# A change to a kernel

A Trainium2 kernel in raw Bass. Each change is traced through the code before it is run; then its result is given, and at the end why.

## The inputs

From the reference program:

~~~python
kernel_name = 'mk_gnn_ffn_d2_gnn_r8_52bdd5'
~~~

The reference program's inputs, by name, type and shape:

~~~text
x: float32 [6250, 256]
src: int32 [200000]
dst: int32 [200000]
edge_type_8: int32 [200000]
L0_gnn_weight: float32 [8, 256, 256]
L0_gnn_h_bias: float32 [256]
L0_gnn_loop_weight: float32 [256, 256]
L0_ffn_W_gat: float32 [256, 16]
L0_ffn_att_src: float32 [4, 4]
L0_ffn_att_dst: float32 [4, 4]
L0_ffn_b_gat: float32 [16]
L0_ffn_ln_gamma: float32 [16]
L0_ffn_ln_beta: float32 [16]
L0_ffn_W1: float32 [4, 256, 512]
L0_ffn_b1: float32 [4, 512]
L0_ffn_W2: float32 [4, 512, 256]
L0_ffn_b2: float32 [4, 256]
L0_ffn_edge_index: int32 [2, 131072]
L1_gnn_W_self: float32 [256, 256]
L1_gnn_W_neigh: float32 [256, 256]
L1_ffn_W_fx: float32 [256, 512]
L1_ffn_b_fx: float32 [512]
L1_ffn_W_x: float32 [256, 512]
L1_ffn_b_x: float32 [512]
L1_ffn_W_slice: float32 [64, 64]
L1_ffn_b_slice: float32 [64]
L1_ffn_W_q: float32 [64, 64]
L1_ffn_W_k: float32 [64, 64]
L1_ffn_W_v: float32 [64, 64]
L1_ffn_W_out: float32 [512, 256]
L1_ffn_b_out: float32 [256]
L1_ffn_temperature: float32 [1, 8, 1, 1]
~~~

## The kernel

This version passes the check below. Parts that the changes do not touch are left out, as marked.

~~~python
from contextlib import ExitStack
import concourse.bass as bass
from concourse import mybir
F32 = mybir.dt.float32
I32 = mybir.dt.int32
BF16 = mybir.dt.bfloat16
F16 = mybir.dt.float16
F32R = mybir.dt.float32r
ALU = mybir.AluOpType
ACT = mybir.ActivationFunctionType
AX_X = mybir.AxisListType.X
P = 128
D = 256
# ... lines 14 to 16 left out
NP = NW * P
LAST = N - (NW - 1) * P
RELS = 8
FILLED = 9
E = 200000
GROUP = 8
BODY = 16
RING = 24
NT = -(-E // (P * BODY)) * BODY
NG = NT // GROUP
GROWS = 98
RANGED = 17
EARLY = 528
EGROUP = 4
EGROUPS = EARLY // EGROUP
EROWS = EGROUPS // 2
# ... lines 33 to 39 stand in the diff
GE = 131072
GT = GE // P
LOGE, LOGF = 17, 10
FLAT = 1 << LOGF
TURN = 8
GITEMS = -(-(GT + NW) // TURN) * TURN
GROUND = -(-GITEMS // P)
# ... lines 47 to 50 left out
KEYBIT = 0x40000000
HALFW = 25
STEP = 12
PARTS = 3
DENSE = 8
DWINDOWS = (1, 1, 2, 3, 3, 4, 5, 5)
DSTEPS = (16, 8, 8, 8, 8, 8)
DWIDE = max(DWINDOWS)
LOGD = 14
DTILES = 1 << LOGD - 7
DGROUPS = DTILES // 2
DPARTS = (1 << LOGD) // FLAT
DLOWS = (DENSE << LOGD) // (GROUP * P)
HEADS, EXPERTS = 4, 4
HE = HEADS * EXPERTS
SRCW = HE + HEADS
DSTW = 2 * HEADS
FF = 512
NB = FF // P
ACCW = D + 1
BANK = 512
NOWHERE = 8191
# ... lines 73 to 77 left out
SH, SD, SG = 8, 64, 64
# ... lines 79 to 82 left out
def wait_if(eng, sem, value):
    if not isinstance(value, int) or value > 0:
        eng.wait_ge(sem, value)
class Named:
    pass
class Phase(ExitStack):
# ... lines 89 to 91 left out
    def semaphore(self, name):
# ... lines 93 to 106 left out
        self.eng, self.sem, self.n = eng, sem, 0
    def did(self, instruction):
        instruction.then_inc(self.sem, 1)
        self.n += 1
    def settled(self):
        self.eng.wait_ge(self.sem, self.n)
# ... lines 113 to 115 left out
        sem = lambda name: ctx.semaphore(name)
        sb = lambda name, shape, dt=F32: ctx.enter_context(nc.sbuf_tensor(name, shape, dt))
# ... lines 118 to 121 left out
        counted = sem("c_counted")
# ... lines 123 to 134 left out
        esrc = sb("c_esrc", [P, NT], I32)
# ... lines 136 to 152 left out
        highest = sb("c_highest", [GROWS, 2])
        low = sb("c_low", [GROWS, 2])
# ... lines 155 to 341 left out
        self.v, self.at = v, 0
    def turn(self):
        self.at = 1 - self.at
# ... lines 345 to 347 left out
    source, target = cut(keys[order.at]), cut(keys[1 - order.at])
# ... lines 349 to 354 left out
def rising_stage(eng, keys, order, reach):
    v = order.v
    cut = lambda t: t[:, :].rearrange("p (a o c) -> p a o c", o=2, c=reach)
    source, target = cut(keys[order.at]), cut(keys[1 - order.at])
# ... lines 359 to 369 left out
TABLE_FIRST = 1
TALLIED = GT // GROUP
def table_asked():
    asked, at = [], 3 + LOGF * (LOGF - 1) // 2 + LOGF
    for k in range(LOGF + 1, LOGE + 1):
        asked += [at, at + 3 + k - 7]
        at += 3 + k - 7 + 10
    return asked
def relation_table(nc, b, m):
    OUTS = RELS * D // BANK + 1
    BANKS = 3
    BLOCKS = FLAT // P
    SIDE = BLOCKS // 2
    DIRECT = 2
    HELD = 3
# ... lines 385 to 394 stand in the diff
        pb = lambda name: ctx.enter_context(nc.psum_tensor(name, [P, BANK], F32))
        xw = [sb(f"r_xw{s}", [P, D]) for s in range(HELD)]
        xt = [sb(f"r_xt{s}", [P, KH, P]) for s in range(2)]
        stage = [sb(f"r_stage{s}", [P, RELS * D]) for s in range(2)]
        keys = [sb(f"r_keys{s}", [P, FLAT]) for s in range(2)]
# ... lines 400 to 406 left out
        onehot = [sb(f"r_onehot{s}", [P, P]) for s in range(RING)]
        away = [sb(f"r_away{s}", [P, P]) for s in range(2)]
        turned = pb("r_turned")
        flipped = [pb(f"r_flipped{s}") for s in range(2)]
        product = [pb(f"r_product{c}") for c in range(BANKS)]
        sums = [pb(f"r_sums{s}") for s in range(2)]
        keyed = sem("r_keyed")
# ... lines 414 to 416 left out
        copied = sem("r_copied")
        multiplied = sem("r_multiplied")
        evacuated = sem("r_evacuated")
        stored = [sem(f"r_stored{s}") for s in range(2)]
        zeroed = sem("r_zeroed")
        sorting = sem("r_sorting")
# ... lines 423 to 426 left out
        gathered = [sem(f"r_gathered{s}") for s in range(RING)]
        parted = sem("r_parted")
        matched = [sem(f"r_matched{s}") for s in range(2)]
        summed = sem("r_summed")
        added = sem("r_added")
# ... lines 432 to 436 left out
        def _(eng):
# ... lines 438 to 453 left out
            eng.dma_start(b.sorted[GT:GT + 1, :], guard[:, :]).then_inc(kept, 16)
            eng.wait_ge(kept, 48)
            eng.wait_ge(stored[0], 16 * (NW // 2 + 1))
            eng.wait_ge(stored[1], 16 * (NW // 2))
        @block.gpsimd
        def _(eng):
            eng.iota(digits[:, 0, :], pattern=[[1, P]], base=0, channel_multiplier=0).then_inc(numbered, 1)
            eng.iota(odd[:, 0:1], pattern=[[0, 1]], base=0, channel_multiplier=1).then_inc(numbered, 1)
            eng.memset(ring[:, :, D:ACCW], 1.0).then_inc(numbered, 1)
# ... lines 463 to 474 stand in the diff
            order = Sorted(v)
            def sort():
                step = 0
                eng.wait_ge(keyed, 32)
# ... lines 479 to 575 left out
                v.settled()
                assert order.at == flipped_from(TABLE_FLIPS)
# ... lines 578 to 596 stand in the diff
            for t in range(0, RING, 2):
                match(t)
            eng.wait_ge(b.written, 16 * RUNS)
            eng.wait_ge(transposed, DIRECT)
            eng.memset(b.x[:, :, :], 0.0).then_inc(zeroed, 1)
            for _ in range(TABLE_FIRST):
# ... lines 603 to 619 stand in the diff
            def turn(w):
                wait_if(eng, copied, w)
                if w < DIRECT:
                    source = b.x[:, w, :]
                else:
                    eng.wait_ge(brought[w % HELD], 16 * ((w - DIRECT) // HELD + 1))
                    source = xw[w % HELD][:, :]
# ... lines 627 to 649 left out
            def flip(n):
                eng.wait_ge(asked, n + 1)
                for side in range(2):
                    for q in range(SIDE):
                        at = (side * SIDE + q) * P
# ... lines 655 to 659 left out
            for w in range(NW):
                eng.wait_ge(copied, w + 1)
                if w + 1 < NW:
                    turn(w + 1)
                for c in range(OUTS):
                    multiply(w, c)
                    for t in tiles_at(step_of(w, c), 0):
# ... lines 667 to 673 stand in the diff
            def copy(w):
                eng.wait_ge(transposed, w + 1)
                wait_if(eng, multiplied, (w - 1) * OUTS)
                eng.activation(xt[w % 2][:, :, :].rearrange("p k n -> p (k n)"), turned[:, 0:D],
                               ACT.Copy).then_inc(copied, 1)
            def evacuate(w, c):
                n = OUTS * w + c
                eng.wait_ge(multiplied, n + 1)
                if c == 0:
                    wait_if(eng, stored[w % 2], 16 * (w // 2))
                if c < OUTS - 1:
                    eng.activation(stage[w % 2][:, c * BANK:(c + 1) * BANK], product[n % BANKS][:, :],
                                   ACT.Copy).then_inc(evacuated, 1)
                else:
                    eng.activation(b.acc[:, w, 0:D], product[n % BANKS][:, 0:D], ACT.Copy).then_inc(evacuated, 1)
# ... lines 689 to 695 stand in the diff
                               scale=-1.0).then_inc(matched[1], 1)
            copy(0)
            for t in range(1, RING - 1, 2):
                match(t)
            for w in range(NW):
                if w + 1 < NW:
                    copy(w + 1)
                for c in range(OUTS):
                    evacuate(w, c)
# ... lines 705 to 711 stand in the diff
    asked, at = [], 2
    for n in stages:
        at += n
        asked.append(at - 1)
        at += 1 if at % 2 == 0 else 2
    return asked
SORTED_BY = [1 + LOGF * (LOGF - 1) // 2 + LOGF] + [n for k in range(LOGF + 1, LOGD + 1) for n in (k - 6, 7)] + [3]
ASKED = turned_after(SORTED_BY)
BLOCKS = FLAT // P
def relation_sums(nc, b, m, table):
    ONEHOTS = 12
    RING = 19
    SIGNS = 12
    LEAD = 8
# ... lines 726 to 743 stand in the diff
        ring = sb("e1_ring", [P, RING, ACCW])
        onehot = [sb(f"e1_onehot{s}", [P, P]) for s in range(ONEHOTS)]
        sums = [ctx.enter_context(nc.psum_tensor(f"e1_sums{s}", [P, BANK], F32)) for s in range(SUMS)]
        source = sb("d_source", [P, FLAT], I32)
        target = sb("d_target", [P, FLAT], I32)
        held = sb("d_held", [P, FLAT])
        spare = sb("d_spare", [P, KH * RELS * P])
        near = spare[:, 0:FLAT]
        turned = spare[:, :].rearrange("p (k n) -> p k n", k=KH)
        half = sb("d_half", [P, FLAT // 2])
        keys = [ctx.enter_context(nc.psum_tensor(f"d_keys{s}", [P, FLAT], F32)) for s in range(2)]
# ... lines 755 to 759 left out
        oddsign = sb("d_oddsign", [P, 1])
        pick = sb("d_pick", [P, 2, P])
# ... lines 762 to 767 stand in the diff
        highest = sb("d_highest", [P, DENSE], I32)
        window = sb("d_window", [P, DENSE], I32)
        over = sb("d_over", [P, DENSE])
        origin = sb("d_origin", [P, DENSE])
# ... lines 772 to 777 stand in the diff
        tallied = sem("k_tallied")
        emptied = sem("k_emptied")
        flipped = sem("e1_flipped")
# ... lines 781 to 783 left out
        restored = sem("e1_restored")
        offset = sem("e1_offset")
        biased = sem("e1_biased")
        counted = sem("e1_counted")
        cleared = sem("e1_cleared")
        gathered = [sem(f"e1_gathered{s}") for s in range(RING)]
        matched = sem("e1_matched")
        summed = sem("e1_summed")
        added = sem("e1_added")
        keyed = sem("d_keyed")
# ... lines 794 to 796 left out
        ordered = sem("d_ordered")
        asked = sem("d_asked")
# ... lines 799 to 814 stand in the diff
            eng.wait_ge(known, 2)
            eng.dma_start(m["scr_ddst"], held[:, :]).then_inc(stored, 16)
# ... lines 817 to 822 stand in the diff
            def pair(side, reach):
                cut = lambda x: x[:, :].rearrange("p (a o c) -> p a o c", o=2, c=reach)
                eng.activation(half[:, :].rearrange("p (a c) -> p a c", c=reach), cut(keys[side])[:, :, 1, :],
                               ACT.Copy).then_inc(halved, 1)
# ... lines 827 to 865 left out
                        yield
            def sign_of(t):
# ... lines 868 to 881 stand in the diff
            eng.iota(digits[:, 0, :], pattern=[[1, P]], base=0, channel_multiplier=0).then_inc(numbered, 1)
            eng.iota(odd[:, 0:1], pattern=[[0, 1]], base=0, channel_multiplier=1).then_inc(numbered, 1)
            for t in range(TILES):
                if t >= RING:
                    eng.wait_ge(summed, t - RING + 1)
                    eng.sem_inc(cleared, 1)
                eng.indirect_dma_start(ring[:, t % RING, 0:D], None, table, bass.IndirectOffsetOnAxis(
                    ap=b.erow[:, EARLY + t:EARLY + t + 1], axis=0)).then_inc(gathered[t % RING], 16)
        @block.vector
        def _(eng):
            v = Chain(eng, ordered)
            def compare(side, out, reach, rising):
# ... lines 894 to 896 left out
                for u in range(2):
                    one, two = cut(keys[side])[:, :, u, :, 0, :], above[:, :, u, :, :]
                    v.did(eng.tensor_tensor(cut(out)[:, :, u, :, u, :], one, two, ALU.min))
                    v.did(eng.tensor_tensor(cut(out)[:, :, u, :, 1 - u, :], one, two, ALU.max))
            def rise(side, out, reach):
                cut = lambda x: x[:, :].rearrange("p (a o c) -> p a o c", o=2, c=reach)
                above = half[:, :].rearrange("p (a c) -> p a c", c=reach)
# ... lines 904 to 916 stand in the diff
                yield
                v.settled()
                v.did(eng.tensor_tensor(keys[0][:, :].bitcast(I32), source[:, :], target[:, :], ALU.bitwise_or))
# ... lines 920 to 993 left out
                assert slot == ASKED[n] + 1
                for _ in range(1 - slot % 2, 2):
                    slot += 1
                    yield
# ... lines 998 to 1013 stand in the diff
                yield
                assert slot == ASKED[n] + 1
# ... lines 1016 to 1048 left out
                for i in range(DENSE):
                    v.did(eng.tensor_scalar(over[:, i:i + 1], over[:, i:i + 1], float(DWINDOWS[i] * P), None, ALU.is_ge))
                v.did(eng.tensor_scalar(worst[:, 0:1], worst[:, 0:1], float(P), None, ALU.is_ge))
                v.settled()
                v.did(eng.tensor_reduce(worst[:, 1:2], over[:, :], AX_X, ALU.max))
# ... lines 1054 to 1060 stand in the diff
                v.did(eng.tensor_scalar(origin[:, :], window[:, :], float(P), worst[:, 0:1], ALU.mult, ALU.add))
                yield
# ... lines 1063 to 1070 left out
                for i in range(DENSE):
                    v.did(eng.tensor_scalar(around[:, :, i, :], spread(held)[:, :, i, :], float(DWINDOWS[i] * P),
                                            -float(DWINDOWS[i] * P), ALU.is_ge, ALU.mult))
                v.settled()
# ... lines 1075 to 1080 stand in the diff
                n = EARLY // GROUP + g
                w = eng.value_load(b.wbase[0:1, n:n + 1], min_val=0, max_val=NW - 1)
                eng.wait_ge(summed, (g + 1) * GROUP)
                wait_if(eng, added, adds(g))
                if joined.n:
                    joined.settled()
                for side, mask in ((0, b.within), (1, b.beyond)):
                    window = b.accs[:, bass.ds(w + side, 1), :].rearrange("p a c -> p (a c)")
                    eng.scalar_tensor_tensor(window, sums[g % SUMS][:, 0:ACCW], mask[:, n:n + 1], window,
                                             ALU.mult, ALU.add).then_inc(added, 1)
                if g < TALLIED:
                    eng.tensor_tensor(b.times[:, :], b.times[:, :], sums[g % SUMS][:, CAT:CAT + NW], ALU.add).then_inc(added, 1)
            def mark(u):
                wait_if(eng, tallied, GROUP * (u - HIGHS + 1))
# ... lines 1095 to 1101 stand in the diff
                                turning[:, :].rearrange("p (k n) -> p k n", k=KH)).then_inc(laid, 1)
            def join(c, g):
                eng.wait_ge(multiplied, c + 1)
                wait_if(eng, added, adds(g))
# ... lines 1106 to 1113 left out
            sorting = sort()
# ... lines 1115 to 1118 left out
            for t in range(TILES):
# ... lines 1120 to 1133 left out
                if t - 1 == PUT(CHUNKS * PUTS):
                    join(CHUNKS - 1, summing)
                if t in bias_at:
# ... lines 1137 to 1142 stand in the diff
            joined.settled()
            eng.wait_ge(biased, RUNS)
        @block.tensor
        def _(eng):
            eng.wait_ge(counted, 1)
# ... lines 1148 to 1160 left out
            def put(c, f):
# ... lines 1162 to 1169 left out
                if f == FILLS:
                    eng.wait_ge(laid, (c + 1) * FILLS)
                    wait_if(eng, merged, c)
                    for q in range(RELS):
                        at = P - ENODES - ENODES * q
                        eng.matmul(product[:, D:ACCW], b.nodes[:, at:at + P], b.counted[:, c * RELS + q:c * RELS + q + 1],
                                   start=(q == 0), stop=(q == RELS - 1))
                for r in (2 * (f - FILLS), 2 * (f - FILLS) + 1):
                    for k in range(KH):
                        mm = eng.matmul(product[:, 0:D], turned[:, k, :].rearrange("p (n r) -> p r n", r=RELS)[:, r, :],
# ... lines 1180 to 1185 stand in the diff
                eng.matmul(sums[t // GROUP % SUMS][:, CAT:CAT + NW], sign[t % SIGNS][:, :],
                           hot[t // GROUP % HIGHS][:, t % GROUP, :], start=False, stop=(t % GROUP == GROUP - 1),
                           skip_group_check=True).then_inc(tallied, 1)
            for t in range(TILES):
# ... lines 1190 to 1195 stand in the diff
                if t % GROUP == 0:
                    wait_if(eng, added, adds(g - SUMS + 1))
                if t % GROUP and t < GT:
                    tally(t)
                eng.wait_ge(matched, t + 1)
                eng.wait_ge(gathered[t % RING], 16 * (t // RING + 1))
                eng.matmul(sums[g % SUMS][:, 0:ACCW], onehot[t % ONEHOTS][:, :], ring[:, t % RING, :],
                           start=(t % GROUP == 0), stop=(t % GROUP == GROUP - 1)).then_inc(summed, 1)
                if t % GROUP == 0 and t < GT:
                    tally(t)
def neighbour_sums(nc, b, table, halves):
    ONEHOTS = BODY
    RING = 12
    MARKS = 8
    TIMES = 3
    AHEAD = 8
    FROM = DENSE * DTILES
    TILES = NT - FROM
# ... lines 1214 to 1221 left out
    TOTALS = 4
# ... lines 1223 to 1230 left out
    for k, at in enumerate(tile_of):
# ... lines 1232 to 1236 left out
    def column(tile):
        return tile % BLOCKS * P + tile // BLOCKS
    with Phase(nc) as ctx:
        sem = lambda name: ctx.semaphore(name)
        sb = lambda name, shape, dt=F32: ctx.enter_context(nc.sbuf_tensor(name, shape, dt))
        ring = sb("e2_ring", [P, RING, 2, D], F32R)
        onehot = [sb(f"e2_onehot{s}", [P, P], F32R) for s in range(ONEHOTS)]
        rampw = sb("e2_rampw", [P, DWIDE * P], F16)
        rampr = sb("e2_rampr", [P, P], BF16)
        zeros = sb("e2_zeros", [P, BANK], BF16)
        row = [sb(f"e2_row{s}", [P, 2, P], BF16) for s in range(MARKS // 2)]
        place = [sb(f"e2_place{s}", [P, DWIDE * P], BF16) for s in range(MARKS)]
        times = [sb(f"e2_times{s}", [P, DWIDE * P], F32R) for s in range(TIMES)]
        loads = sb("e2_loads", [P, AHEAD, 2, D], F32R)
        sums = [ctx.enter_context(nc.psum_tensor(f"e2_sums{s}", [P, BANK], F32)) for s in range(2)]
        tally = [ctx.enter_context(nc.psum_tensor(f"e2_tally{s}", [P, BANK], F32)) for s in range(2)]
        total = [ctx.enter_context(nc.psum_tensor(f"e2_total{s}", [P, 2, D], F32)) for s in range(TOTALS)]
        numbered = sem("e2_numbered")
        cleared = sem("e2_cleared")
        gathered = [sem(f"e2_gathered{s}") for s in range(RING)]
        matched = sem("e2_matched")
        summed = sem("e2_summed")
        added = sem("e2_added")
        fetched = [sem(f"e2_fetched{s}") for s in range(AHEAD)]
        marked = sem("e2_marked")
        tallied = sem("e2_tallied")
        copied = sem("e2_copied")
# ... lines 1264 to 1279 left out
            def copy(g):
                wait_if(eng, spread, g - TIMES + 1)
                for u, (at, n) in enumerate(chunks(g), units[g]):
                    eng.wait_ge(tallied, u + 1)
                    eng.activation(times[g % TIMES][:, at:at + n], tally[u % 2][:, 0:n], ACT.Copy).then_inc(copied, 1)
# ... lines 1285 to 1302 left out
            def add(g):
                w = eng.value_load(b.wbase[0:1, FROM // GROUP + g:FROM // GROUP + g + 1], min_val=0, max_val=NW - 1)
                eng.wait_ge(summed, (g + 1) * GROUP)
                if a.n:
                    a.settled()
                if k.n:
                    k.settled()
                for side, mask in ((0, b.within), (1, b.beyond)):
                    window = b.accs[:, bass.ds(w + side, 1), 0:D].rearrange("p a c -> p (a c)")
                    a.did(eng.scalar_tensor_tensor(window, sums[g % 2][:, 0:D], mask[:, FROM // GROUP + g:FROM // GROUP + g + 1],
                                                   window, ALU.mult, ALU.add))
# ... lines 1314 to 1354 left out
            def outer(g):
                eng.wait_ge(marked, 4 * (g + 1))
                for u, (at, n) in enumerate(chunks(g), units[g]):
                    wait_if(eng, copied, u - 1)
                    for two in range(2):
                        mm = eng.matmul(tally[u % 2][:, 0:n], row[g % (MARKS // 2)][:, two, :],
                                        place[(2 * g + two) % MARKS][:, at:at + n],
                                        start=(two == 0), stop=(two == 1))
                    mm.then_inc(tallied, 1)
            def inner(g):
                n, c = block(g), g // COUPLE
                if g % COUPLE == 0:
                    wait_if(eng, taken, TAKEN_BY[c])
                    for s in banks[c]:
                        eng.matmul(total[s][:, :, :].rearrange("p w d -> p (w d)"), zeros[:, 0:P], zeros[:, :],
                                   start=True, stop=False, skip_group_check=True)
                eng.wait_ge(copied, units[g + 1])
                eng.wait_ge(fetched[g % AHEAD], 16 * (g // AHEAD + 1))
                for q in range(DWINDOWS[n]):
                    for half in range(2):
                        mm = eng.matmul(part(n, q), times[g % TIMES][:, q * P:(q + 1) * P],
                                        loads[:, g % AHEAD, half, :], start=False, stop=False, skip_group_check=True)
                mm.then_inc(spread, 1)
# ... lines 1378 to 1397 left out
        sem = lambda name: ctx.semaphore(name)
        sb = lambda name, shape, dt=F32: ctx.enter_context(nc.sbuf_tensor(name, shape, dt))
# ... lines 1400 to 1405 left out
        onehot = sb(f"{use}_onehot", [P, P])
        sums = ctx.enter_context(nc.psum_tensor(f"{use}_sums", [P, BANK], F32))
        counted = sem(f"{use}_counted")
        brought = sem(f"{use}_brought")
        indexed = sem(f"{use}_indexed")
        gathered = sem(f"{use}_gathered")
# ... lines 1412 to 1414 left out
        added = sem(f"{use}_added")
# ... lines 1416 to 1472 left out
def attention_inputs(nc, b, m, a):
    COLS = GROUND * P
    WAYS = 3
    AHEAD = 2
# ... lines 1477 to 1480 left out
    CHUNKS = -(-GROUND // CHUNK)
# ... lines 1482 to 1484 left out
        sem = lambda name: ctx.semaphore(name)
        sb = lambda name, shape, dt=F32: ctx.enter_context(nc.sbuf_tensor(name, shape, dt))
# ... lines 1487 to 1490 left out
        count = sb("i_count", [P, NW])
# ... lines 1492 to 1494 left out
        inner = sb("i_inner", [NW, 1])
# ... lines 1496 to 1505 left out
        window = sb("i_window", [P, GROUND])
        windowt = sb("i_windowt", [GROUND, P], I32)
        column = sb("i_column", [GROUND, 2, P])
        columni = sb("i_columni", [GROUND, P], I32)
        tile = sb("i_tile", [P, GROUND], I32)
        keys = sb("i_keys", [P, GROUND, P], I32)
# ... lines 1512 to 1514 left out
        near = sb("i_near", [P, GROUND, P], BF16)
# ... lines 1516 to 1530 left out
        counted = ctx.enter_context(nc.psum_tensor("i_counted", [P, BANK], F32))
# ... lines 1532 to 1540 left out
        placed = sem("i_placed")
        tiled = sem("i_tiled")
        gathered = sem("i_gathered")
# ... lines 1544 to 1546 left out
        stored = sem("i_stored")
# ... lines 1548 to 1560 left out
        copied = sem("g_copied")
# ... lines 1562 to 1824 left out
            def copy(w):
                eng.wait_ge(transposed, w + 1)
                eng.wait_ge(tidied, 1)
                eng.wait_ge(joined, JOINED[w // RUN] + 1)
                eng.activation(b.xt[:, :, w * P:(w + 1) * P], turned[w % WAYS][:, 0:D].rearrange("p (k n) -> p k n", k=KH),
                               ACT.Copy).then_inc(copied, 1)
# ... lines 1831 to 1842 left out
        sem = lambda name: ctx.semaphore(name)
        sb = lambda name, shape, dt=F32: ctx.enter_context(nc.sbuf_tensor(name, shape, dt))
# ... lines 1845 to 1848 left out
        target = sb("q_target", [P, 1])
        node = sb("q_node", [P, NW])
        match = sb("q_match", [P, P])
# ... lines 1852 to 1867 left out
        widened = sem("q_widened")
# ... lines 1869 to 1871 left out
        gathered = sem("q_gathered")
# ... lines 1873 to 1875 left out
        copied = sem("q_copied")
# ... lines 1877 to 1882 left out
        fetched = sem("q_fetched")
        brought = sem("q_brought")
        figured = sem("q_figured")
        ready = sem("q_ready")
        powered = sem("q_powered")
        current_at = sem("q_current_at")
        placed = sem("q_placed")
        totalled = sem("q_totalled")
        added = sem("q_added")
        block = ctx.enter_context(nc.Block())
        STEPS = 5 + HEADS
# ... lines 1894 to 2088 left out
        sem = lambda name: ctx.semaphore(name)
        sb = lambda name, shape, dt=F32: ctx.enter_context(nc.sbuf_tensor(name, shape, dt))
        index = [sb(f"t_index{s}", [P, TURN], I32) for s in range(2)]
        source = [sb(f"t_source{s}", [P, TURN, SRCW]) for s in range(2)]
        near = [sb(f"t_near{s}", [P, TURN, P], BF16) for s in range(2)]
        pick = [sb(f"t_pick{s}", [P, TURN, P], BF16) for s in range(2)]
        place = [sb(f"t_place{s}", [P, TURN, P], BF16) for s in range(2)]
        parts = [sb(f"t_parts{s}", [P, TURN, PARTS, SRCW], BF16) for s in range(2)]
        ramp = sb("t_ramp", [P, P], BF16)
# ... lines 2098 to 2102 left out
        target = sb("t_target", [P, TURN, DSTW])
# ... lines 2104 to 2126 left out
        stored = [sem(f"t_stored{s}") for s in range(2)]
        indexed = sem("t_indexed")
        cleared = sem("t_cleared")
        gathered = [sem(f"t_gathered{q}") for q in range(2 * TURN)]
        spread = [sem(f"t_spread{s}") for s in range(2)]
        matched = sem("t_matched")
        placed = sem("t_placed")
# ... lines 2134 to 2226 left out
            def copy(t, s):
                eng.tensor_copy(index[s][:, :], a.esrc[:, bass.ds(TURN * t, TURN)]).then_inc(indexed, 1)
            def match(t, s):
                wait_if(eng, looked, t - 1)
                eng.wait_ge(spread[s], 8 * (t - s) + 16)
                eng.tensor_scalar(pick[s][:, :, :], near[s][:, :, :], a.partition[:, 0:1], None,
                                  ALU.is_equal).then_inc(matched, 1)
# ... lines 2234 to 2399 left out
        sb = lambda name, shape, dt=F32: ctx.enter_context(nc.sbuf_tensor(name, shape, dt))
        sem = lambda name: ctx.semaphore(name)
        own = sb("s_own", [P, 3, NW, HEADS])
        sums = sb("s_sums", [P, NW, SRCW])
# ... lines 2404 to 2494 left out
    SLOTS = FETCHED
# ... lines 2496 to 2498 left out
        outputs, fetched = a.outputs, a.fetched
# ... lines 2500 to 2505 left out
        counted = ctx.semaphore("m_counted")
# ... lines 2507 to 2571 left out
        sem = lambda name: ctx.semaphore(name)
        sb = lambda name, shape, dt=F32: ctx.enter_context(nc.sbuf_tensor(name, shape, dt))
# ... lines 2574 to 2579 left out
        mask = [sb(f"n_mask{s}", [P, D]) for s in range(WAYS)]
# ... lines 2581 to 2595 left out
        copied = sem("n_copied")
# ... lines 2597 to 2605 left out
        added = sem("n_added")
        cleared = sem("n_cleared")
        stored = [sem(f"n_stored{s}") for s in range(WAYS)]
        headed = sem("n_headed")
        parted = sem("n_parted")
# ... lines 2611 to 2744 left out
            def copy(w):
                eng.wait_ge(transposed, w + 1)
                wait_if(eng, multiplied, w - 1)
                eng.activation(xt[w % 2][:, :, :].rearrange("p k n -> p (k n)"), turned[w % 2][:, 0:D],
                               ACT.Copy).then_inc(copied, 1)
# ... lines 2750 to 2777 left out
        sb = lambda name, shape, dt=F32: ctx.enter_context(nc.sbuf_tensor(name, shape, dt))
# ... lines 2779 to 2813 left out
        sem = lambda name: ctx.semaphore(name)
        sb = lambda name, shape: ctx.enter_context(nc.sbuf_tensor(name, shape, F32))
# ... lines 2816 to 2826 left out
        bias = ctx.enter_context(nc.psum_tensor("l_bias", [P, BANK], F32))
# ... lines 2828 to 2832 left out
        added = sem("l_added")
# ... lines 2834 to 2908 left out
        sem = lambda name: ctx.semaphore(name)
        sb = lambda name, shape: ctx.enter_context(nc.sbuf_tensor(name, shape, F32))
# ... lines 2911 to 2914 left out
        total = sb("k_total", [P, SH])
# ... lines 2916 to 2921 left out
        flipped = pb("k_flipped")
# ... lines 2923 to 2925 left out
        copied = sem("k_copied")
# ... lines 2927 to 2974 left out
            def copy(w, s):
                eng.wait_ge(transposed, w + 1)
                wait_if(eng, scored, w - 1)
                eng.activation(xt[s][:, :, :].rearrange("p k n -> p (k n)"), turned[:, s * D:(s + 1) * D],
                               ACT.Copy).then_inc(copied, 1)
# ... lines 2980 to 3030 left out
def slice_attention(nc, b, f):
    with Phase(nc) as ctx:
        sem = lambda name: ctx.semaphore(name)
        sb = lambda name, shape: ctx.enter_context(nc.sbuf_tensor(name, shape, F32))
        pb = lambda name: ctx.enter_context(nc.psum_tensor(name, [P, BANK], F32))
# ... lines 3036 to 3202 left out
def build(nc, m):
# ... lines 3204 to 3217 left out
    with ExitStack() as ctx:
# ... lines 3219 to 3230 left out
        with ExitStack() as inner:
# ... lines 3232 to 3244 left out
            edges = lambda scope, n: scope.enter_context(nc.sbuf_tensor(f"edst{n}", [P, NT], F32))
# ... lines 3246 to 3269 left out
            with ExitStack() as second:
                b.edst = edges(second, 2)
                b.esrc = second.enter_context(nc.sbuf_tensor("esrc2", [P, NT], I32))
# ... lines 3273 to 3284 left out
def laid_out(i, np):
# ... lines 3286 to 3288 left out
    src, kind, dst = rows(i["src"], 0), rows(i["edge_type_8"], 0), rows(i["dst"], NOWHERE)
    edge = i["L0_ffn_edge_index"]
# ... lines 3291 to 3296 stand in the diff
        "gsrc_cols": columns(edge[0]), "gdst_cols": columns(edge[1]),
        "weight": i["L0_gnn_weight"], "h_bias": i["L0_gnn_h_bias"], "loop_weight": i["L0_gnn_loop_weight"],
# ... lines 3299 to 3321 left out
~~~

## The check

Each version is built for the chip and then run in the instruction-level simulator with its race detector on. The run must end, and the outputs must be finite and agree with the reference within bounds. A version can fail by a data race, a semaphore race, a deadlock, NaN or inf, wrong values, a read of memory that it has not written, or a refusal by the build. The simulator fills memory that was never written with NaN and refuses most reads of bytes that still belong to an earlier tile. The race detector takes semaphore waits and drains, with what follows from them, as order. Queue order serves between TensorE's matmuls and transposes, except in the row-tile case below; on another engine it does not order a compute instruction's write after an earlier compute instruction's read, whatever the distance. It also counts as data races, when nothing orders them, two engines on one PSUM bank and 32-partition quadrant, reads included; two matmuls from different row tiles of one tiling mode into one bank and quadrant; and two Pool instructions in which different Q7 cores both read or both write the same 16 partitions, the cores being counted from each operand's start partition. A wait on an engine's compute instruction covers its earlier compute instructions. Most reads of SBUF or PSUM bytes last written under another tensor's name are refused, padding included.

## Change 1, to the kernel above

~~~diff
--- before.py
+++ after.py
@@ -33,7 +33,9 @@
 RUN = 7
 RUNS = NW // RUN
 MINE = 6
-SORTB = 14
+SORTB = 6
+SKIP = 128
+STEPPED = 9
 ENODES = P // RELS
 EWINDOWS = 48
 ELIMIT = (EWINDOWS - 1) * ENODES
@@ -385,10 +387,14 @@
     RING = 8
     TAIL = 8
     STEPS = OUTS * NW
-    FLIPPED = [RING + 2 * (n - TABLE_FIRST) + 3 for n in table_asked()]
+    TILES = EARLY - SKIP
+    FIRST = SKIP // EGROUP
+    step_at = lambda n: RING + 1 + (n - TABLE_FIRST) * STEPPED // 5
+    FLIPPED = [step_at(n) + 2 for n in table_asked()]
+    stepping = [step_at(n) for n in range(TABLE_FIRST, table_asked()[-1] + 12)]
     step_of = lambda w, c: OUTS * w + c
-    tiles_at = lambda n, lead: range((EARLY - TAIL) * n // STEPS + lead, (EARLY - TAIL) * (n + 1) // STEPS + lead)
-    assert FLIPPED[-1] + 12 < EARLY - TAIL
+    tiles_at = lambda n, lead: range((TILES - TAIL) * n // STEPS + lead, (TILES - TAIL) * (n + 1) // STEPS + lead)
+    assert FLIPPED[-1] < TILES - TAIL and stepping[-1] < TILES
     with Phase(nc) as ctx:
         sem = lambda name: ctx.semaphore(name)
         sb = lambda name, shape, dt=F32: ctx.enter_context(nc.sbuf_tensor(name, shape, dt))
@@ -463,12 +469,12 @@
             eng.wait_ge(numbered, 3)
             eng.wait_ge(b.written, 16 * RUNS)
             eng.sem_inc(cleared, 1)
-            for t in range(EARLY):
+            for t in range(TILES):
                 if t >= RING:
                     eng.wait_ge(summed, t - RING + 1)
                     eng.sem_inc(cleared, 1)
                 eng.indirect_dma_start(ring[:, t % RING, 0:D], None, m["rows1"], bass.IndirectOffsetOnAxis(
-                    ap=b.esrc[:, t:t + 1], axis=0)).then_inc(gathered[t % RING], 16)
+                    ap=b.esrc[:, SKIP + t:SKIP + t + 1], axis=0)).then_inc(gathered[t % RING], 16)
         @block.vector
         def _(eng):
             v = Chain(eng, sorting)
@@ -578,19 +584,19 @@
                 eng.tensor_copy(b.lasts[:, :], keys[flipped_from(TABLE_FLIPS)][:, P - 1:FLAT:P]).then_inc(zeroed, 1)
                 yield
             def add(g):
-                w = eng.value_load(b.ebase[0:1, g:g + 1], min_val=0, max_val=EWINDOWS - 2)
+                w = eng.value_load(b.ebase[0:1, FIRST + g:FIRST + g + 1], min_val=0, max_val=EWINDOWS - 2)
                 eng.wait_ge(summed, (g + 1) * EGROUP)
                 wait_if(eng, added, 4 * g)
                 for side, mask in ((0, b.ewithin), (1, b.ebeyond)):
                     window = b.x[:, bass.ds(w + side, 1), :].rearrange("p a c -> p (a c)")
                     count = b.counted[:, bass.ds(w + side, 1)]
-                    eng.scalar_tensor_tensor(window, sums[g % 2][:, 0:D], mask[:, g:g + 1], window,
+                    eng.scalar_tensor_tensor(window, sums[g % 2][:, 0:D], mask[:, FIRST + g:FIRST + g + 1], window,
                                              ALU.mult, ALU.add).then_inc(added, 1)
-                    eng.scalar_tensor_tensor(count, sums[g % 2][:, D:ACCW], mask[:, g:g + 1], count,
+                    eng.scalar_tensor_tensor(count, sums[g % 2][:, D:ACCW], mask[:, FIRST + g:FIRST + g + 1], count,
                                              ALU.mult, ALU.add).then_inc(added, 1)
             def match(t):
                 wait_if(eng, summed, t - RING + 1)
-                eng.tensor_scalar(onehot[t % RING][:, :], b.ramp[:, 0:P], b.edst[:, t:t + 1], None,
+                eng.tensor_scalar(onehot[t % RING][:, :], b.ramp[:, 0:P], b.edst[:, SKIP + t:SKIP + t + 1], None,
                                   ALU.is_equal).then_inc(matched[0], 1)
             eng.memset(guard[:, :], KEYBIT | (TRASH * P) << 13).then_inc(zeroed, 1)
             sort_steps = sort()
@@ -603,17 +609,16 @@
                 next(sort_steps)
             eng.wait_ge(numbered, 3)
             eng.wait_ge(zeroed, 2)
-            for t in range(EARLY):
-                if t >= RING:
-                    if t % 2 == 0:
-                        match(t)
-                    else:
-                        next(sort_steps, None)
+            for t in range(TILES):
+                if t >= RING and t % 2 == 0:
+                    match(t)
+                if t in stepping:
+                    next(sort_steps, None)
                 if t % EGROUP == EGROUP - 1 and t // EGROUP >= 1:
                     add(t // EGROUP - 1)
             assert next(sort_steps, None) is None
-            add(EGROUPS - 1)
-            eng.wait_ge(added, 4 * EGROUPS)
+            add(EGROUPS - FIRST - 1)
+            eng.wait_ge(added, 4 * (EGROUPS - FIRST))
             eng.wait_ge(zeroed, 3)
         @block.tensor
         def _(eng):
@@ -667,7 +672,7 @@
                         gather_sum(t)
                         if t in FLIPPED:
                             flip(FLIPPED.index(t))
-            for t in range(EARLY - TAIL, EARLY):
+            for t in range(TILES - TAIL, TILES):
                 gather_sum(t)
         @block.scalar
         def _(eng):
@@ -689,7 +694,7 @@
             def match(t):
                 n = t // 2
                 wait_if(eng, matched[1], n - 1)
-                eng.activation(away[n % 2][:, :], b.ramp[:, 0:P], ACT.Abs, bias=b.edst[:, t:t + 1], scale=-1.0).then_inc(parted, 1)
+                eng.activation(away[n % 2][:, :], b.ramp[:, 0:P], ACT.Abs, bias=b.edst[:, SKIP + t:SKIP + t + 1], scale=-1.0).then_inc(parted, 1)
                 wait_if(eng, summed, t - RING + 1)
                 eng.wait_ge(parted, n + 1)
                 eng.activation(onehot[t % RING][:, :], away[n % 2][:, :], ACT.Relu, bias=b.ones[:, 0:1],
@@ -705,7 +710,7 @@
                     for t in tiles_at(step_of(w, c), RING - 1):
                         if t % 2 == 1:
                             match(t)
-            for t in range(EARLY - TAIL + RING - 1, EARLY):
+            for t in range(TILES - TAIL + RING - 1, TILES):
                 if t % 2 == 1:
                     match(t)
 def turned_after(stages):
@@ -726,18 +731,25 @@
     HIGHS = 3
     CAT = ACCW + 7
     SUMS = 2
-    SLOTS = (3, 10)
+    SLOTS = (1, 4)
+    LOADS = 3
+    WIDE = 3
+    MARKED = 2
+    EVERY = 5
+    FROM = 446
+    LASTING = FROM + EVERY * (DGROUPS + 1)
     TILES = NT - EARLY
     GROUPS = TILES // GROUP
     CHUNKS = EWINDOWS * ENODES // P
     FILLS = RELS // 2
     PUTS = 2 * FILLS
-    PUT = lambda n: BODY // 2 + 2 * n
-    bias_at = [TILES // 2 + GROUP * j for j in range(RUNS)]
+    PUT = lambda n: LASTING + 4 + 3 * n
+    bias_at = [TILES - 80 + GROUP * j for j in range(RUNS)]
     adds = lambda g: 2 * g + min(g, TALLIED)
     slot_at = lambda n: SORTB * (1 + n // 2) + SLOTS[n % 2]
     put_at = {PUT(n): divmod(n, PUTS) for n in range(CHUNKS * PUTS)}
-    assert SORTB * (2 + ASKED[-1] // 2 + 6) < TILES and PUT(CHUNKS * PUTS) < SORTB * 20
+    column = lambda tile: tile % BLOCKS * P + tile // BLOCKS
+    assert SORTB * (2 + ASKED[-1] // 2 + 6) < FROM and PUT(CHUNKS * PUTS) + 30 < bias_at[0]
     with Phase(nc) as ctx:
         sem = lambda name: ctx.semaphore(name)
         sb = lambda name, shape, dt=F32: ctx.enter_context(nc.sbuf_tensor(name, shape, dt))
@@ -762,6 +774,15 @@
         first = spare[:, FLAT:FLAT + FLAT // 2]
         gap = spare[:, FLAT + FLAT // 2:2 * FLAT]
         firsti = sb("d_firsti", [1, FLAT // 2], I32)
+        early = sb("d_early", [P, 1])
+        loads = source.bitcast(F32)[:, 0:LOADS * ACCW].rearrange("p (s c) -> p s c", c=ACCW)
+        row = half[:, 0:MARKED * P].bitcast(BF16).rearrange("p (s two n) -> p s two n", s=MARKED, two=2)
+        rampr = half[:, MARKED * P:MARKED * P + P // 2].bitcast(BF16)
+        placed = half[:, MARKED * P + P // 2:MARKED * P + P // 2 + P]
+        place = target.bitcast(BF16)[:, 0:2 * MARKED * WIDE * P].rearrange("p (s n) -> p s n", n=WIDE * P)
+        rampw = target.bitcast(F16)[:, 2 * MARKED * WIDE * P:2 * MARKED * WIDE * P + WIDE * P]
+        times = held[:, 0:2 * WIDE * P].rearrange("p (s n) -> p s n", s=2)
+        counts = [keys[0][:, s * BANK:s * BANK + WIDE * P] for s in range(2)]
         bias = sb("e1_bias", [P, D])
         high = sb("d_high", [P, DLOWS], I32)
         lowest = sb("d_lowest", [P, DENSE], I32)
@@ -772,6 +793,7 @@
         sides = sb("d_sides", [P, 2, DENSE])
         worst = sb("d_worst", [P, 3])
         turning = ctx.enter_context(nc.psum_tensor("e1_turning", [P, BANK], F32))
+        total = [keys[1][:, 0:ACCW], keys[1][:, BANK:BANK + ACCW], turning[:, 0:ACCW]]
         product = ctx.enter_context(nc.psum_tensor("e1_product", [P, BANK], F32))
         signed = sem("k_signed")
         highed = sem("k_highed")
@@ -799,16 +821,21 @@
         answered = sem("d_answered")
         known = sem("d_known")
         stored = sem("d_stored")
+        ready = sem("y_ready")
+        fetched = [sem(f"y_fetched{s}") for s in range(LOADS)]
+        marked = sem("y_marked")
+        counting = sem("y_counting")
+        copied = sem("y_copied")
+        widened = sem("y_widened")
+        gained = sem("y_gained")
         block = ctx.enter_context(nc.Block())
         @block.sync
         def _(eng):
             eng.dma_start(source[:, :], m["dsrc_rows"]).then_inc(keyed, 16)
             eng.dma_start(target[:, :], m["ddst_rows"]).then_inc(keyed, 16)
+            eng.dma_start(near.bitcast(I32), m["dtype_rows"]).then_inc(keyed, 16)
             eng.dma_start(bias[:, :], m["h_bias"].rearrange("(a d) -> a d", a=1).broadcast_to([P, D])).then_inc(offset, 16)
-            eng.wait_ge(keyed, 32)
-            eng.wait_ge(flipped, CHUNKS * FILLS)
-            eng.dma_start(b.x[:, :, :], m["x"].rearrange("(w p) d -> p w d", p=P)).then_inc(restored, 16)
-            eng.wait_ge(restored, 16)
+            eng.wait_ge(keyed, 48)
             eng.wait_ge(known, 1)
             eng.dma_start(m["scr_dsrc"], near[:, :]).then_inc(stored, 16)
             eng.dma_start(m["scr_dfirst"].rearrange("(a g) -> a g", a=1), firsti[:, :]).then_inc(stored, 16)
@@ -817,6 +844,17 @@
             eng.dma_start(m["scr_dwindow"].rearrange("(a g) -> a g", a=1), window[0:1, :]).then_inc(stored, 16)
             eng.dma_start(m["scr_failed"], worst[:, 2:3]).then_inc(stored, 16)
             eng.dma_start(m["scr_dsides"], sides[:, :, :].rearrange("p s i -> p (s i)")).then_inc(stored, 16)
+            eng.wait_ge(ready, 1)
+            for g in range(DGROUPS):
+                at = g % (BLOCKS // 2) * P + g // (BLOCKS // 2)
+                low = eng.value_load(firsti[0:1, at:at + 1], min_val=0, max_val=NP - P)
+                wait_if(eng, widened, g - LOADS + 1)
+                eng.dma_start(loads[:, g % LOADS, 0:D], m["rows1"][bass.ds(low, P), :]).then_inc(fetched[g % LOADS], 16)
+            for s in range(LOADS):
+                eng.wait_ge(fetched[s], 16 * len(range(s, DGROUPS, LOADS)))
+            eng.wait_ge(flipped, CHUNKS * FILLS)
+            eng.dma_start(b.x[:, :, :], m["x"].rearrange("(w p) d -> p w d", p=P)).then_inc(restored, 16)
+            eng.wait_ge(restored, 16)
             eng.wait_ge(stored, 96)
         @block.scalar
         def _(eng):
@@ -868,14 +906,24 @@
                 wait_if(eng, tallied, t - SIGNS + 1)
                 eng.activation(sign[t % SIGNS][:, :], b.ramp[:, 0:P], ACT.Sign, bias=b.low[:, t:t + 1],
                                scale=1.0).then_inc(signed, 1)
-            ready = 0
+            def copy(g):
+                wait_if(eng, widened, g - 1)
+                eng.wait_ge(counting, g + 1)
+                eng.activation(times[:, g % 2, :], counts[g % 2], ACT.Copy).then_inc(copied, 1)
+            signs = 0
             for n, _ in enumerate(pairs()):
-                while ready < min(GT, slot_at(n) + LEAD):
-                    sign_of(ready)
-                    ready += 1
-            while ready < GT:
-                sign_of(ready)
-                ready += 1
+                while signs < min(GT, slot_at(n) + LEAD):
+                    sign_of(signs)
+                    signs += 1
+            eng.wait_ge(stored, 96)
+            for g in range(DGROUPS):
+                while signs < FROM + EVERY * g + LEAD:
+                    sign_of(signs)
+                    signs += 1
+                copy(g)
+            while signs < GT:
+                sign_of(signs)
+                signs += 1
         @block.gpsimd
         def _(eng):
             eng.memset(ring[:, :, D:ACCW], 1.0).then_inc(counted, 1)
@@ -904,13 +952,14 @@
                 v.did(eng.tensor_tensor(cut(out)[:, :, 0, :], cut(keys[side])[:, :, 0, :], above, ALU.min))
                 v.did(eng.tensor_tensor(cut(out)[:, :, 1, :], cut(keys[side])[:, :, 0, :], above, ALU.max))
             def sort():
-                eng.wait_ge(keyed, 32)
+                eng.wait_ge(keyed, 48)
                 eng.wait_ge(numbered, 2)
                 v.did(eng.tensor_scalar(target[:, :], target[:, :], float(NOWHERE), None, ALU.min))
-                v.did(eng.tensor_scalar(source[:, :], source[:, :], 13, KEYBIT, ALU.logical_shift_left, ALU.bitwise_or))
+                v.did(eng.tensor_scalar(source[:, :], source[:, :], 16, KEYBIT, ALU.logical_shift_left, ALU.bitwise_or))
                 v.did(eng.tensor_scalar(odd[:, 1:2], odd[:, 0:1], 1, None, ALU.bitwise_and))
                 v.did(eng.tensor_scalar(digits[:, 1, :], digits[:, 0, :], DPARTS - 1, None, ALU.bitwise_and))
                 v.settled()
+                v.did(eng.scalar_tensor_tensor(target[:, :], target[:, :], float(RELS), near.bitcast(I32), ALU.mult, ALU.add))
                 v.did(eng.tensor_scalar(oddsign[:, :], odd[:, 1:2], -2.0, 1.0, ALU.mult, ALU.add))
                 v.did(eng.tensor_scalar(digits[:, 2, :], digits[:, 1, :], 1, None, ALU.logical_shift_right))
                 eng.sem_inc(stepped, 1)
@@ -998,16 +1047,20 @@
                 n += 1
                 eng.wait_ge(answered, n)
                 words = keys[0][:, :].bitcast(I32)
-                v.did(eng.tensor_scalar(source[:, :], words, 13, 8191, ALU.logical_shift_right, ALU.bitwise_and))
+                v.did(eng.tensor_scalar(source[:, :], words, 16, 8191, ALU.logical_shift_right, ALU.bitwise_and))
                 slot += 1
                 yield
-                v.did(eng.tensor_scalar(target[:, :], words, 8191, None, ALU.bitwise_and))
+                v.did(eng.tensor_scalar(target[:, :], words, 3, 8191, ALU.logical_shift_right, ALU.bitwise_and))
+                v.did(eng.tensor_scalar(
+                    placed.bitcast(I32).rearrange("p (c q) -> p c q", q=DPARTS),
+                    words.rearrange("p (c i q) -> p c i q", c=BLOCKS, q=DPARTS)[:, :, 0, :], (1 << 16) - 1, None, ALU.bitwise_and))
                 v.did(eng.tensor_copy(pick[:, 0, :], b.ident[:, 0:1].broadcast_to([P, P])))
                 v.did(eng.tensor_copy(pick[:, 1, :], b.ident[:, P - 1:P].broadcast_to([P, P])))
                 slot += 1
                 yield
                 v.settled()
                 v.did(eng.tensor_copy(held[:, :], source[:, :]))
+                v.did(eng.tensor_copy(placed, placed.bitcast(I32)))
                 v.settled()
                 eng.sem_inc(asked, 1)
                 slot += 1
@@ -1054,7 +1107,10 @@
                 v.did(eng.tensor_scalar(sides[:, 0, :], sides[:, 1, :], b.partition[:, 0:1], None, ALU.is_le))
                 v.settled()
                 v.did(eng.tensor_scalar(sides[:, 1, :], sides[:, 0, :], -1.0, 1.0, ALU.mult, ALU.add))
+                v.did(eng.tensor_scalar(early[:, :], highest[:, 0:1], float(WIDE * ENODES), None, ALU.is_ge))
                 v.did(eng.tensor_tensor(worst[:, 2:3], worst[:, 0:1], worst[:, 1:2], ALU.max))
+                v.settled()
+                v.did(eng.tensor_tensor(worst[:, 2:3], worst[:, 2:3], early[:, :], ALU.max))
                 v.settled()
                 v.did(eng.tensor_scalar(worst[:, 0:1], worst[:, 2:3], -float(NP + NOWHERE), None, ALU.mult))
                 v.settled()
@@ -1075,6 +1131,16 @@
                 v.did(eng.tensor_tensor(spread(held), spread(held), around, ALU.add))
                 v.settled()
                 eng.sem_inc(known, 1)
+                yield
+                v.did(eng.scalar_tensor_tensor(b.maxspan[:, :], worst[0:1, 2:3], float(P), b.maxspan[:, :], ALU.mult, ALU.max))
+                v.did(eng.tensor_scalar(b.edst[:, 0:SKIP], b.edst[:, 0:SKIP], 0.0, worst[:, 2:3], ALU.mult, ALU.subtract))
+                v.did(eng.tensor_scalar(placed, placed, worst[:, 0:1], None, ALU.add))
+                v.did(eng.tensor_copy(rampr, b.ramp[:, 0:P]))
+                v.did(eng.tensor_copy(rampw[:, 0:2 * P], b.ramp[:, :]))
+                v.did(eng.tensor_scalar(rampw[:, 2 * P:WIDE * P], b.ramp[:, 0:P], 2.0 * P, None, ALU.add))
+                v.did(eng.memset(loads[:, :, D:ACCW], 1.0))
+                v.settled()
+                eng.sem_inc(ready, 1)
                 yield
             joined = Chain(eng, merged)
             def add(g):
@@ -1095,7 +1161,23 @@
                 eng.tensor_tensor(hot[u % HIGHS][:, :, :], b.ramp[:, 0:NW].unsqueeze(1).broadcast_to([P, GROUP, NW]),
                                   b.high[:, GROUP * u:GROUP * (u + 1)].unsqueeze(2).broadcast_to([P, GROUP, NW]),
                                   ALU.is_equal).then_inc(highed, 1)
+            def mark_group(g):
+                wait_if(eng, counting, g - MARKED + 1)
+                for two in range(2):
+                    tile = 2 * g + two
+                    at = tile % BLOCKS * DPARTS + tile // BLOCKS
+                    eng.tensor_scalar(row[:, g % MARKED, two, :], rampr, near[:, column(tile):column(tile) + 1], None,
+                                      ALU.is_equal).then_inc(marked, 1)
+                    eng.tensor_scalar(place[:, 2 * (g % MARKED) + two, :], rampw, placed[:, at:at + 1], None,
+                                      ALU.is_equal).then_inc(marked, 1)
+            def gain():
+                eng.wait_ge(widened, DGROUPS)
+                for q in range(WIDE):
+                    eng.tensor_tensor(b.x[:, q, :], b.x[:, q, :], total[q][:, 0:D], ALU.add).then_inc(gained, 1)
+                    eng.tensor_tensor(b.counted[:, q:q + 1], b.counted[:, q:q + 1], total[q][:, D:ACCW], ALU.add).then_inc(gained, 1)
             def lay(c, f):
+                if c == 0 and f == 0:
+                    eng.wait_ge(stored, 96)
                 eng.wait_ge(flipped, c * FILLS + f + 1)
                 wait_if(eng, multiplied, c)
                 eng.tensor_copy(turned[:, :, 2 * f * P:2 * (f + 1) * P],
@@ -1137,6 +1219,12 @@
                     lift(bias_at.index(t))
                 if t >= SORTB and t % SORTB in SLOTS:
                     next(sorting, None)
+                if t == FROM - 2:
+                    assert next(sorting, None) is None
+                if FROM <= t < FROM + EVERY * DGROUPS and (t - FROM) % EVERY == 0:
+                    mark_group((t - FROM) // EVERY)
+                if t == LASTING:
+                    gain()
             assert next(sorting, None) is None
             add(GROUPS - 1)
             eng.wait_ge(added, adds(GROUPS))
@@ -1180,6 +1268,20 @@
                                         b.weights[:, k, r, :], start=(r == 0 and k == 0), stop=(r == RELS - 1 and k == KH - 1))
                 if f == PUTS - 1:
                     mm.then_inc(multiplied, 1)
+            def outer(g):
+                eng.wait_ge(marked, 4 * (g + 1))
+                wait_if(eng, copied, g - 1)
+                for two in range(2):
+                    mm = eng.matmul(counts[g % 2], row[:, g % MARKED, two, :], place[:, 2 * (g % MARKED) + two, :],
+                                    start=(two == 0), stop=(two == 1))
+                mm.then_inc(counting, 1)
+            def inner(g):
+                eng.wait_ge(copied, g + 1)
+                eng.wait_ge(fetched[g % LOADS], 16 * (g // LOADS + 1))
+                for q in range(WIDE):
+                    mm = eng.matmul(total[q], times[:, g % 2, q * P:(q + 1) * P], loads[:, g % LOADS, :],
+                                    start=(g == 0), stop=(g == DGROUPS - 1))
+                mm.then_inc(widened, 1)
             def tally(t):
                 eng.wait_ge(signed, t + 1)
                 eng.wait_ge(highed, t // GROUP + 1)
@@ -1190,6 +1292,14 @@
                 for n, slot in enumerate(ASKED):
                     if t == SORTB * (2 + slot // 2):
                         (turn if n < len(ASKED) - 1 else spread)(n)
+                if FROM + 2 <= t and (t - FROM) % EVERY == 2:
+                    k = (t - FROM) // EVERY
+                    if k < DGROUPS:
+                        outer(k)
+                    if 0 < k <= DGROUPS:
+                        inner(k - 1)
+                if t == PUT(0):
+                    eng.wait_ge(gained, 2 * WIDE)
                 if t in put_at:
                     put(*put_at[t])
                 g = t // GROUP
@@ -3291,6 +3401,7 @@
     return {
         "x": np.concatenate([i["x"], np.zeros((NP - N, D), i["x"].dtype)]),
         "src_cols": columns(src), "type_cols": columns(kind), "dst_cols": columns(dst),
+        "dtype_rows": kind[0:P * FLAT].reshape(P, FLAT),
         "dsrc_rows": src[0:P * FLAT].reshape(P, FLAT), "ddst_rows": dst[0:P * FLAT].reshape(P, FLAT),
         "edst_rows": dst[0:EARLY * P].reshape(EROWS, 2, EGROUP * P),
         "dst_rows": dst.reshape(GROWS, NG // GROWS, GROUP * P),
~~~

### Trace

1. Inventory.
- Constants: SORTB 14 to 6, SKIP=128, STEPPED=9.
- `relation_table`: TILES=528-128=400, FIRST=32. Sort steps move to `stepping`, and gathers, matches and masks shift by SKIP or FIRST.
- `relation_sums` constants: SLOTS (1,4), FROM=446, LASTING=446+5*65=771, PUT(n)=775+3n, bias_at from TILES-80.
- New views: `loads` on source, `row`/`rampr`/`placed` on half, `place`/`rampw` on target, `times` on held. `counts` takes keys[0]. `total` takes keys[1] and turning.
- Sync: third keyed DMA, 64 row loads, later x restore.
- Scalar: `wait_ge(stored, 96)`, then signs interleaved with `copy(g)`.
- Vector: key layout, `placed`, `early`, `ready`, `mark_group`, `gain`.
- Tensor: `outer`, `inner`, wait on gained.
- Host: `dtype_rows`.

2. Table stepping. step_at(n)=9+(n-1)*9//5. Asked steps are 58, 65, 75, 83, 93, 102, 112, 122, 132, 143, 153, 165, 175, 188. Can the vector wait for a flip that needs a match it has not issued? The flip stands at s+2, after gather_sum(s+2). A gap of one occurs only where (n-1)%5 is 0. The residues here are 2,4,4,2,2,1,1,1,1,2,2,4,4,2. The next step is therefore always at s+2, and `match(t)` precedes `next(sort_steps, None)` in that trip. The last flip is 345+2=347<392, and the last step is n=199 at 365<400. No cycle follows.

3. Early groups. EGROUPS-FIRST=132-32=100 groups, 400 tiles. The final add is g=99, reading mask column 131, and the final wait is 400. First, middle and last columns are 32, 82 and 131, all inside 132. This closes.

4. Key format. Source shifted by 16 with 13 bits reaches bit 28; KEYBIT is bit 30, so every key is a finite positive float. `target*8+near` is at most 8191*8+7=65535, exact below 2^24. Decoding by 16 and 3 with mask 8191 matches. `placed` keeps 16 bits.

5. View sizes. loads use 771 of 1024 words. row is words 0..255, rampr 256..319 and placed 320..447 of half's 512. place takes 1536 bf16 and rampw ends at 1920 of 2048. times takes 768 of 1024. counts are 384 words in each of two banks; total takes three different banks. Fp16 holds 0..383 exactly. For placed, tile 9 gives at=1*16+1=17, the column decoded from words c=1,q=1. For firsti, g=63 gives 3*128+15=399<512.

6. Group pipeline. mark_group(g) runs at 446+5g and waits counting g-1. outer(g) runs at 448+5g and waits marked 4(g+1) and copied g-1, so counts[g%2] has been read. copy waits widened g-1, so times[g%2] is free. inner(63) is at 768, gain at 771 waits widened 64, and PUT(0)=775 waits gained 6. For g=0 the scalar supplies signs to 454 before copy(0); outer(0) stands at tile 448, so the supply suffices. Each later trip adds five. Steady state closes. The path from `lay` back through flipped, gained, widened, copied, counting and marked orders the write of spare after the reads of near.

7. Entry to the pipeline is different: before the first extra sign, the scalar runs `eng.wait_ge(stored, 96)`. Which signs exist at that time? Those of `while signs < min(GT, slot_at(n) + LEAD)` during `pairs()`. The sixth store needs `wait_ge(known, 2)`, so it needs the vector's dense sort to finish. Does that finish need tensor tiles beyond the signs?

8. Slots by hand. SORTED_BY is 56, then (4,7),(5,7),(6,7),(7,7), then 3. turned_after gives 57, 62, 71, 77, 85, 92, 101, 109, 117, 121. Slot 121 belongs to the source, target and held steps, after which `asked` calls for `spread`. The tensor issues spread at t=6*(2+60)=372.

9. How far does pairs() go? Its body is left out. Its last line is a `yield` at 24 columns, inside two nested loops of a function whose body starts at 16, so it ends inside stage loops rather than in a straight tail. The last sorting stage ends at slot 117, with padding to 118 or 119. slot_at(118)=361 gives 369 signs; slot_at(119)=364 gives 372 signs. This end is inferred, not printed.

10. With 369 signs: tensor tile 369 has 369%8=1, so `tally(369)` comes before its sum and waits `signed >= 370`. The scalar is parked on stored. spread at 372 is never issued, and the vector, at about slot 123 (t=376), waits `answered`. The cycle is scalar on stored, sync on known, vector on answered, tensor on signed.

11. With 372 signs: spread goes out at the head of trip 372, and the sum of 371 is done. Tile 372 (372%8=4) then waits signed 373. A one-hot ring of 12 would let vector matches run about 11 tiles on, to about 383, but `add(46)` in trip 380 waits summed 376. The sort must then reach the second `known` by slot 124 (t=379). From slot 123 the vector must take the answers, compute highest, window, over, worst, origin and around, with printed and omitted yields between; the assertion reserves twelve slots after 121. Known likely falls beyond 383, so the same cycle holds. Only a pairs() that yields through those slots avoids it.

12. Before the change no such wait existed: `while ready < GT` followed pairs() directly and fed tally without stored. The new wait is placed before the sign loop that should carry tiles up to 446.

13. Remaining places. TILES=1568-528=1040. PUT(48)=919, +30=949<960, so the assertion holds. The sort budget is 6*68=408<446. Restoring x waits flipped 24, which comes from puts after gain. In `gain` each instruction has one PSUM input and one SBUF input, legal under the Trainium skill's PSUM page, which allows a VectorE instruction one tensor input from PSUM. Each DMA slot has its own fetched semaphore, and its reuse waits widened. rampw, rampr and loads' ones are settled before `ready`; marks follow on the same vector stream. No race is seen in the printed lines. Writers of firsti are left out.

14. Weighing. The arithmetic, aliases and steady pipeline close. The wait on stored before signs past about 369 to 372 closes a cycle through known and signed on every schedule, if pairs() ends with the stages. Its length is unseen, which leaves room for a pass. The forecast is a hang in relation_sums near tile 370.

Verdict before the run: it deadlocks (chance of passing: 35 in 100).

### Result

The version deadlocked.

~~~text
DeadlockException: Deadlock detected!
simulate(): machine quiescent with 5 timeline(s) still parked — deadlock:
  Core 0: ACT waits for SP, SP waits for DVE, DVE waits for PE, PE waits for ACT.
  The program has branches, so an instruction said to be still to come may never run.
  Core 0: ACT is stuck at I-13352 (EventSemaphore, just before kernel.py:907): d_stored (Sem145) is 0 and must be >= 96. SP I-11423 (DMACopy, kernel.py:840) would add 16, but SP is stuck at it; 5 more instructions would add to it.
  Core 0: SP is stuck at I-11423 (DMACopy, kernel.py:840): d_known (Sem144) is 0 and must be >= 1. DVE I-22916 (EventSemaphore, just before kernel.py:1203) would add 1, but comes 13 instructions after I-22885, where DVE is stuck; 1 more instruction would add to it.
  Core 0: DVE is stuck at I-22885 (EventSemaphore, just before kernel.py:1155): e1_summed (Sem135) is 378 and must be >= 384. PE I-29602 (Matmult, kernel.py:1312) would add 1, but comes 3 instructions after I-29598, where PE is stuck; 661 more instructions would add to it.
  Core 0: PE is stuck at I-29598 (EventSemaphore, just before kernel.py:1288): k_signed (Sem102) is 378 and must be >= 379. ACT I-13353 (Activation, kernel.py:907) would add 1, but comes 1 instruction after I-13352, where ACT is stuck; 645 more instructions would add to it.
  Core 0: PL is stuck at I-16787 (EventSemaphore, just before kernel.py:936): e1_summed (Sem135) is 378 and must be >= 379. PE I-29602 (Matmult, kernel.py:1312) would add 1, but comes 3 instructions after I-29598, where PE is stuck; 661 more instructions would add to it.
~~~

## Trying a fix

Steps 7 to 12 found this cycle. The message gives its place: `pairs()` ended at n=121, so slot_at 370 plus LEAD 8 left `k_signed` at 378, while `d_known` was still 0. Signs up to tile 453 must precede the `stored` wait; only `copy(0)`, overwriting `held`, needs it.

~~~diff
--- before.py
+++ after.py
@@ -916,9 +916,10 @@
                     sign_of(signs)
                     signs += 1
-            eng.wait_ge(stored, 96)
             for g in range(DGROUPS):
                 while signs < FROM + EVERY * g + LEAD:
                     sign_of(signs)
                     signs += 1
+                if g == 0:
+                    eng.wait_ge(stored, 96)
                 copy(g)
             while signs < GT:
~~~

Signs 378 to 453 now need only `tallied`, so the tensor and vector engines can reach tile 448, past the end of the sort. The stores then complete before `copy(0)` writes `times` over `held`, and `inner(0)` at trip 453 finds its copy. The order of that overwrite is kept. The remaining risk is a race or wrong value in the new pipeline, or in left-out lines, which the hang hid. Chance of passing: 77 in 100.

The patched version passed the check.

The pass confirms that the added `stored` wait came too early in the sign supply, and that nothing else in the checked program fails; the patched version was not run on a chip. It cures the fault: `copy(0)` still waits for the stores before it overwrites `held`, and no part of the change is given up. No other printed wait needs mending. The try counts steps 8, 9 and 11 among those that found the cycle, though their slot numbers are off. Its "must" is also too strict: only the signs that carry the vector engine to its second `known` must precede the `stored` wait, and the sort has ended by tile 444.

## Why change 1 failed

The deciding rule comes from the code and the message: no engine may wait for a result that needs its own later instructions. Before the change, the scalar engine's remaining signs waited only for `tallied`, which their own predecessors feed. A chip would hang too; the Trainium skill's page on debugging hangs lists an unsatisfiable set of semaphore waits as a cause.

The trace in hindsight. The forecast was right, and steps 7, 10 and 12 found the cycle; several numbers around them were false.
- Step 8, "(4,7),(5,7),(6,7),(7,7)": k runs from 11 to 14, so k−6 gives 5, 6, 7, 8. The requests are 57, 63, 71, 78, 87, 95, 103, 112, 121, 125. "Slot 121" becomes 125, and "t=6*(2+60)=372" for spread becomes 6·(2+62) = 384.
- Step 9, "The last sorting stage ends at slot 117": it is 121, and 369 or 372 signs should be 378.
- Step 10, "waits `answered`": the vector engine waits for `summed` 384, in `add(47)`, and not "at about slot 123 (t=376)".
- Step 11, "spread goes out at the head of trip 372": it stands at trip 384, so it is not issued, and "twelve slots after 121" are after 125.
- Step 13, "6*68=408": it is 6·(2+62+6) = 420, still below 446.
- Step 14, "near tile 370": it is tile 378.

Steps 9 to 11 guessed at the left-out body of `pairs()`. The count of 378 fits an end at n = 121. Step 11's doubt whether `known` comes in time is settled too: it stays 0.

To carry over. When a wait is added on an engine that also feeds a pipeline in step with others, count what it has issued by then. Check that this supply carries the other engines to the increment awaited.
